# A change to a kernel

A Trainium2 kernel in raw Bass. Each change is traced through the code before it is run; then its result is given, and at the end why.

## The inputs

From the reference program:

~~~python
kernel_name = 'mk_xattn_seq_d2_seqx_r2_b4c051'
~~~

The reference program's inputs, by name, type and shape:

~~~text
x: float32 [4, 1024, 512]
ctx_1024: float32 [4, 64, 512]
L0_xattn_Wq_s: float32 [16, 512, 32]
L0_xattn_bq_s: float32 [16, 32]
L0_xattn_Wk_s: float32 [16, 512, 32]
L0_xattn_bk_s: float32 [16, 32]
L0_xattn_Wv_s: float32 [16, 512, 32]
L0_xattn_bv_s: float32 [16, 32]
L0_xattn_W1: float32 [512, 512]
L0_xattn_b1: float32 [512]
L0_xattn_g1: float32 [512]
L0_xattn_be1: float32 [512]
L0_xattn_Wq_c: float32 [16, 512, 32]
L0_xattn_bq_c: float32 [16, 32]
L0_xattn_Wk_c: float32 [16, 512, 32]
L0_xattn_bk_c: float32 [16, 32]
L0_xattn_Wv_c: float32 [16, 512, 32]
L0_xattn_bv_c: float32 [16, 32]
L0_xattn_W2: float32 [512, 512]
L0_xattn_b2: float32 [512]
L0_xattn_g2: float32 [512]
L0_xattn_be2: float32 [512]
L0_xattn_g3: float32 [512]
L0_xattn_be3: float32 [512]
L0_xattn_Wf1: float32 [512, 2048]
L0_xattn_bf1: float32 [2048]
L0_xattn_Wf2: float32 [2048, 512]
L0_xattn_bf2: float32 [512]
L1_xattn_Wt: float32 [512, 512]
L1_xattn_bt: float32 [512]
L1_xattn_Wv: float32 [512, 512]
L1_xattn_bv: float32 [512]
L1_xattn_Wg: float32 [512, 1024]
L1_xattn_bg: float32 [512]
L1_xattn_gamma: float32 [512]
L1_xattn_beta: float32 [512]
~~~

## The kernel

This version passes the check below. Parts that the changes do not touch are left out, as marked.

~~~python
import numpy as np
import concourse.bass as bass
from concourse import mybir
from contextlib import ExitStack
F32 = mybir.dt.float32
F32R = mybir.dt.float32r
BF16 = mybir.dt.bfloat16
ALU = mybir.AluOpType
ACT = mybir.ActivationFunctionType
AX = mybir.AxisListType.X
NB, T, C, H, DH = 4, 1024, 512, 16, 32
S = 64
KT = 4
EPS = 1e-5
SCALE = 1.0 / (DH ** -0.5)
NEG = -1e30
COLS = (("g1", 4), ("be1", 4), ("g2", 4), ("be2", 4), ("g3", 4), ("be3", 4), ("bq_s", 4), ("bk_s", 4), ("bv_s", 4),
        ("bq_c", 4), ("bk_c", 4), ("bf1", 16), ("bt", 4), ("bv1", 4))
class Signal:
    def __init__(self, sem, base=0):
        self.sem, self.base = sem, base
    def again(self, n):
        return Signal(self.sem, self.base + n)
# ... lines 24 to 26 left out
    def wait_ge(self, signal, n):
        n += signal.base
        if self.passed.get(id(signal.sem), 0) < n:
            self.passed[id(signal.sem)] = n
            self.e.wait_ge(signal.sem, n)
class Space:
    pass
# ... lines 34 to 60 left out
    e.matmul(dst, lh, rh, start=start, stop=False)
    e.matmul(dst, lh, rl, start=False, stop=False)
    return e.matmul(dst, ll, rh, start=False, stop=stop)
# ... lines 64 to 79 left out
def ln_times(b, qt, ld, lnT):
    d = 0.7 * (lnT - ld)
    out = [(ld, ("ld", b, qt))] + [(ld + (0.4 + 0.1 * i) * d, ("st", b, qt, i)) for i in range(2)]
    out += [(ld + 0.6 * d, ("va", b, qt)), (ld + 0.9 * d, ("rs", b, qt))]
    out += [(ld + (1.1 + 0.1 * i) * d, ("nm", b, qt, i)) for i in range(2)]
    for kp in range(2):
        at = lnT + 0.05 * kp
        out += [(at, ("lnT", b, qt, kp)), (at + 0.01, ("lnh", b, qt, kp)), (at + 0.03, ("lnl", b, qt, kp))]
    return out
def proj_times(g, c2, wq, start, end):
    out = [(start + (end - start) * k / 4, ("pj", g, c2, wq, k)) for k in range(KT)]
    return out + [(end, ("pjh", g, c2, wq)), (end + 0.03, ("pjl", g, c2, wq))]
# ... lines 92 to 101 left out
def attn_steps(g, c2):
# ... lines 103 to 108 left out
                yield ("pv", g, c2, j - 1), 800 * (512 - max(0, 128 * (j - 1 - 4 * c2))) / 512
# ... lines 110 to 132 stand in the diff
            at = (g - 1.8, g - 1.6, g - 1.4, g - 1.2)
# ... lines 134 to 141 stand in the diff
            end = g + (1 if c2 else cut)
# ... lines 143 to 214 left out
def program(nc, A, out):
    top = ExitStack()
    with top:
        sems = {}
        def sem(name):
            if name not in sems:
                sems[name] = Signal(top.enter_context(nc.semaphore(name)))
            return sems[name]
        def sb(ctx, name, shape, dt=F32):
            return ctx.enter_context(nc.sbuf_tensor(name, shape, dt))
        psum = top.enter_context(nc.psum_tensor("psum", [128, 8, 512], F32))
        bank = [psum[:, i, :] for i in range(8)]
        dram = lambda name, shape: nc.dram_tensor(name, shape, F32, kind="Internal").ap()
# ... lines 228 to 230 left out
        wh_d, wl_d = dram("wh_d", [C, C]), dram("wl_d", [C, C])
        vp_d, wvp_d, u_d = dram("vp_d", [NB, C]), dram("wvp_d", [NB, C]), dram("u_d", [NB, C])
        rs_d = dram("rs_d", [32, 4, 512])
        gb_d, cb_d = dram("gb_d", [1, C]), dram("cb_d", [NB, 1])
        x_d = A["x"].rearrange("b t c -> (b t) c")
        out_d = out.rearrange("b t c -> (b t) c")
        ident = sb(top, "ident", [128, 128])
        identb = sb(top, "identb", [128, 128], BF16)
        mask_ts = sb(top, "mask_ts", [128, 512], BF16)
        mask_st = sb(top, "mask_st", [128, 128], BF16)
        cols = sb(top, "cols", [128, 68])
        small = sb(top, "small", [128, 2, 128])
# ... lines 243 to 246 left out
        half = sb(top, "half", [128, 8])
        col_at, n = {}, 0
        for name, width in COLS:
            col_at[name] = n
            n += width
        def col(name, k, rows=slice(0, 128)):
            return cols[rows, col_at[name] + k:col_at[name] + k + 1]
        s_half, s_const, s_identb, d_cols, s_fence = sem("s_half"), sem("s_const"), sem("s_identb"), sem("d_cols"), sem("s_fence")
# ... lines 255 to 257 left out
        def stats_dve(e, w, xs, sm, s_ds, at, s_sq, sq_at, ready):
# ... lines 259 to 276 left out
            w.wait_ge(s_ds, at + 2 * nt + 4)
            e.tensor_scalar(u, u, -0.5, 1.5, ALU.mult, ALU.add).then_inc(s_ds.sem, 1)
            w.wait_ge(s_ds, at + 2 * nt + 5)
            e.tensor_tensor(r, r, u, ALU.mult).then_inc(s_ds.sem, 1)
        def stats_act(e, w, nt, sm, s_ds, at, s_sq):
            w.wait_ge(s_ds, at + 2 * nt + 1)
# ... lines 283 to 411 stand in the diff
        for s in O1:
            if s[0] == "lnT" or (s[0] == "vm" and s[3] == 0):
                Q.useA[s if s[0] == "lnT" else s[:3]] = len(Q.useA)
            if s[0] == "pj" and s[4] == 0:
                Q.useP[s[:4]] = len(Q.useP)
            if s[0] in ("mx", "mxT"):
# ... lines 418 to 422 left out
            if s[0] == "pv":
# ... lines 424 to 429 stand in the diff
        d_sa = sem("d_sa")
        d_cmp, d_rw, d_rs = sem("d_cmp"), sem("d_rw"), sem("d_rs")
        s_ones, s_set1, s_oh, s_wh1, s_wl1 = (sem(n) for n in ("s_ones", "s_set1", "s_oh", "s_wh1", "s_wl1"))
        s_bmm, s_bw = sem("s_bmm"), sem("s_bw")
        s_ds1, s_rs1, s_nrm, s_xh1, s_xl1 = (sem(n) for n in ("s_ds1", "s_rs1", "s_nrm", "s_xh1", "s_xl1"))
# ... lines 435 to 442 left out
        def bankA(u):
            return bank[BA[u % len(BA)]]
# ... lines 445 to 460 left out
        def freeM(w, u):
            if u >= len(BM):
                kind = Q.kindM[u - len(BM)]
                if kind[0] == "mx":
# ... lines 465 to 482 stand in the diff
                        w.wait_ge(s_bmm, 1)
# ... lines 484 to 499 stand in the diff
                                    Q.stage[2 * wq + part][:, ts].bitcast(F32)).then_inc(stk(par, wq, c2).sem, 16)
                elif s[0] == "f0":
                    f = s[1]
                    w.wait_ge(s_freeS, Q.useS["fin", f] + 1)
                    e.dma_start(cmp[f % 2], Q.esum[f % 2][0][0:128:32, :]).then_inc(d_cmp.sem, 16)
# ... lines 505 to 508 left out
                elif s[0] == "f2":
# ... lines 510 to 515 stand in the diff
                    (b, gg), c2 = divmod(f // 2, 4), f % 2
                    w.wait_ge(s_rec, f + 1)
# ... lines 518 to 524 stand in the diff
                            pattern=[[-1, 4], [0, 128]], channel_multiplier=1).then_inc(s_set1.sem, 1)
            w.wait_ge(s_set1, 2)
            for s in O1:
                if s[0] == "rs":
                    _, b, qt = s
                    n, sm = 4 * b + qt, small[:, qt % 2, :]
# ... lines 531 to 534 left out
                elif s[0] == "pv" and s[3]:
                    _, g, c2, j = s
                    off = max(0, 128 * (j - 4 * c2))
                    for i in range(4):
                        at = Q.slot[g, c2, j, i]
# ... lines 540 to 545 left out
                        e.tensor_tensor(es, es, er, ALU.add).then_inc(s_add.sem, 1)
# ... lines 547 to 560 stand in the diff
                    _, b, qt, kp = s
                    u = Q.useA[s]
                    freeA(w, u)
# ... lines 564 to 570 stand in the diff
                    b, gg = divmod(g, 4)
                    u = Q.useP["pj", g, c2, wq]
                    if k == 0:
                        freeP(w, u)
                    w.wait_ge(s_wl1, 4 * wq + 4)
# ... lines 576 to 581 left out
                elif s[0] == "mx":
                    _, g, r = s
                    ti, h0, per, c0, wd, diag = MAXU[r]
                    par, u = g % 2, Q.useM[s]
# ... lines 586 to 605 left out
                elif s[0] == "vm":
                    _, b, st, k = s
# ... lines 608 to 617 left out
                elif s[0] == "sc":
                    _, g, c2, j, i = s
                    par, off, u = g % 2, max(0, 128 * (j - 4 * c2)), Q.useS[s]
                    ps = bankS(u)
                    freeS(w, u)
# ... lines 623 to 629 stand in the diff
                        t = e.matmul(ps[:, off:off + 128], identb[:], mask_st[:], start=False, stop=True)
                    t.then_inc(s_fillS.sem, 1)
                elif s[0] == "pv":
                    _, g, c2, j = s
                    gg, nj, off = g % 4, 4 * c2 + 4, max(0, 128 * (j - 4 * c2))
                    for i in range(4):
# ... lines 636 to 641 stand in the diff
                                 start=j == 0, stop=j == nj - 1).then_inc(s_pv.sem, 1)
                elif s[0] == "fin":
# ... lines 644 to 648 left out
                    for i in range(4):
                        w.wait_ge(s_add, Q.slot[g, c2, 4 * c2 + 3, i] + 1)
# ... lines 651 to 659 stand in the diff
                        e.activation(Q.W["qkv"[j]][0][:, k, :], raw1(j)[:, k, :], ACT.Identity, bias=0.0,
                                     scale=col("g1", k)).then_inc(s_wh1.sem, 1)
                elif s[0] == "lnh":
                    _, b, qt, kp = s
                    u = Q.useA["lnT", b, qt, kp]
# ... lines 665 to 670 left out
                elif s[0] == "pjh":
                    _, g, c2, wq = s
# ... lines 673 to 675 left out
                    if g:
                        w.wait_ge(stk((g - 1) % 2, wq, c2), 48 * ((g - 1) // 2 + 1))
                    e.activation(Q.stage[2 * wq][:, 512 * c2:512 * c2 + 512], bankP(u), ACT.Identity,
                                 bias=col(("bq_s", "bk_s")[wq], g % 4), scale=1.0).then_inc(s_hi.sem, 1)
                elif s[0] == "tq":
                    _, g, c2, i = s
                    u = Q.useM["mxT", g, c2]
# ... lines 683 to 688 stand in the diff
                    _, b, st = s
                    u = Q.useA["vm", b, st]
                    w.wait_ge(s_fillA, u + 1)
                    if b:
                        w.wait_ge(s_pv, Q.pv[4 * b - 1, 1, st, 3] + 1)
                    e.activation(Q.v[:, st, :], bankA(u), ACT.Copy).then_inc(s_v.sem, 1)
                elif s[0] == "sc":
# ... lines 696 to 698 left out
                    if j:
                        at = Q.slot[g, c2, j, i]
                        dst = Q.er[:, at % 8, off:512]
                        if at >= 8:
                            w.wait_ge(s_add, at - 7)
                            w.wait_ge(s_pv, Q.pv[Q.slot_of[at - 8]] + 1)
                        else:
                            w.wait_ge(s_wl1, 12)
# ... lines 707 to 713 stand in the diff
                elif s[0] == "sao":
                    _, g, c2 = s
# ... lines 716 to 736 stand in the diff
                        w.wait_ge(s_wh1, 4 * j + k + 1)
                        e.scalar_tensor_tensor(Wl[:, k, :], raw1(j)[:, k, :], col("g1", k), Wh[:, k, :].bitcast(F32),
# ... lines 739 to 752 stand in the diff
                    _, b, qt = s
                    n, sm = 4 * b + qt, small[:, qt % 2, :]
                    w.wait_ge(s_ds1, 5 * n + 4)
                    e.tensor_scalar(sm[:, 96:98], sm[:, 64:68].rearrange("p (t a) -> p t a", a=2)[:, :, 1], EPS, None,
                                    ALU.add).then_inc(s_ds1.sem, 1)
# ... lines 758 to 764 stand in the diff
                    w.wait_ge(s_xh1, 8 * b + 2 * qt + kp + 1)
                    e.tensor_tensor(xl, bankA(u).rearrange("p (k t) -> p k t", k=2), xh.bitcast(F32),
                                    ALU.subtract).then_inc(s_xl1.sem, 1)
                elif s[0] == "pjl":
# ... lines 769 to 774 stand in the diff
                    _, g, r = s
                    ti, h0, per, c0, wd, diag = MAXU[r]
                    u, mx = Q.useM[s], Q.mx[:, g % 2, :]
# ... lines 778 to 780 left out
                    at = 4 * ti + h0 if diag else 32 + 4 * (ti - 4) + h0
# ... lines 782 to 789 left out
                elif s[0] == "mxm":
                    g = s[1]
                    mx = Q.mx[:, g % 2, :]
# ... lines 793 to 873 left out
            e.dma_start(R.ct[:], A["ctxT"].rearrange("(k p) n -> p k n", p=128)).then_inc(d_ct2.sem, 16)
# ... lines 875 to 1031 left out
                        e.activation(R.ah[:, k, :], R.sx[:, k, :], ACT.Identity, bias=col("bv_s", k), scale=1.0).then_inc(s_ah.sem, 1)
# ... lines 1033 to 1040 left out
                    e.activation(R.ys[k % 2][:], bank[u % 3], ACT.Identity, bias=col("be2", k), scale=col("g2", k)).then_inc(s_y2.sem, 1)
# ... lines 1042 to 1047 left out
                    e.activation(R.qh[c % 2][:, m, :], bank[u % 3], ACT.Identity, bias=col("bq_c", m), scale=1.0).then_inc(s_qh.sem, 1)
# ... lines 1049 to 1056 left out
                                     ACT.Identity, bias=col("bk_c", m, r), scale=1.0).then_inc(s_kh.sem, 1)
# ... lines 1058 to 1094 left out
                        e.scalar_tensor_tensor(R.al[:, k, :], R.sx[:, k, :], col("bv_s", k), R.ah[:, k, :].bitcast(F32),
                                               ALU.add, ALU.subtract).then_inc(s_al.sem, 1)
# ... lines 1097 to 1123 left out
                    e.scalar_tensor_tensor(R.ql[c % 2][:, m, :], bank[u % 3], col("bq_c", m), R.qh[c % 2][:, m, :].bitcast(F32),
                                           ALU.add, ALU.subtract).then_inc(s_ql.sem, 1)
# ... lines 1126 to 1132 left out
                        e.scalar_tensor_tensor(dl, bank[5 + u % 3][r, 0:256].rearrange("p (b s) -> p b s", s=S), col("bk_c", m, r),
                                               dh.bitcast(F32), ALU.add, ALU.subtract).then_inc(s_kl.sem, 1)
# ... lines 1135 to 1178 left out
        with ExitStack() as ctx:
# ... lines 1180 to 1188 left out
            F.bfb = sb(ctx, "bfb", [128, C])
# ... lines 1190 to 1197 stand in the diff
        s_ds3, s_sq3 = [s_ds1.again(80), sem("s_ds3")], [s_rcp.again(32), sem("s_sq3")]
        s_nm3, s_bx3 = [s_nrm.again(32), sem("s_nm3")], [s_add.again(len(Q.slot)), s_pv.again(len(Q.pv))]
        s_fill3, s_y3 = [s_fillA.again(64), s_fillM.again(720)], [s_xh1.again(32), s_red.again(688)]
        s_x3, s_r3 = [s_xl1.again(32), s_tq.again(128)], [s_hi.again(64), s_freeS.again(len(Q.useS))]
        s_h3, s_out3, s_o3 = [s_lo.again(64), s_rec.again(32)], [s_fillS.again(len(Q.useS)), sem("s_out3")], [
# ... lines 1203 to 1328 left out
                                 bias=col("be3", k), scale=col("g3", k)).then_inc(s_y3[p].sem, 1)
# ... lines 1330 to 1340 left out
                                     bias=col("bf1", m), scale=1.0).then_inc(s_r3[p].sem, 1)
# ... lines 1342 to 1428 left out
        G.use = {}
# ... lines 1430 to 1526 left out
        def dve4(e, w):
            for s in O4:
# ... lines 1529 to 1555 left out
                elif s[0] == "be":
# ... lines 1557 to 1559 left out
                    e.tensor_tensor(g[:], g[:], G.rows[:, 1, :], ALU.add).then_inc(s_be.sem, 1)
        block = top.enter_context(nc.Block())
        def run(e, phases):
# ... lines 1563 to 1585 stand in the diff
    from concourse import mybir as _mybir
    from concourse.bass_utils import run_bass_kernel_spmd as _run
    f = {k[9:] if k.startswith("L") else k: _np.asarray(a) for k, a in inputs.items() if not k.startswith("L1")}
    g = {k[9:]: _np.asarray(a) for k, a in inputs.items() if k.startswith("L1")}
    heads = lambda w: w.transpose(1, 0, 2).reshape(512, 512)
    column = lambda v: v.reshape(-1, 128).T
    lay = {"x": f["x"], "ctxT": f["ctx_1024"].reshape(256, 512).T}
    stacked = lambda w: w.reshape(-1, 4, 4, 32).transpose(0, 1, 3, 2).reshape(-1, 512)
    for s in "sc":
        for n in "qkv":
            lay[f"W{n}_{s}"] = heads(f[f"W{n}_{s}"])
            lay[f"b{n}_{s}"] = f[f"b{n}_{s}"].reshape(512)
# ... lines 1598 to 1610 stand in the diff
    nc = _bacc.Bacc("TRN2", target_bir_lowering=False, num_devices=1, dynamic_dma_scratch_size=1024)
    arrays, aps = {}, {}
    for n, a in lay.items():
        a = _np.ascontiguousarray(a)
# ... lines 1615 to 1620 left out
~~~

## The check

Each version is built for the chip and then run in the instruction-level simulator with its race detector on. The run must end, and the outputs must be finite and agree with the reference within bounds. A version can fail by a data race, a semaphore race, a deadlock, NaN or inf, wrong values, a read of memory that it has not written, or a refusal by the build. The simulator fills memory that was never written with NaN and refuses most reads of bytes that still belong to an earlier tile.

## Change 1, to the kernel above

~~~diff
--- before.py
+++ after.py
@@ -110,23 +110,38 @@
     yield ("none",), 200
 def order1():
     cut = 0.29
-    t = [(-2.5, ("wld", 0)), (-2.4, ("wld", 1)), (-2.05, ("wld", 2)), (-2.15, ("wh", 0)), (-1.95, ("wh", 1)), (-1.6, ("wh", 2))]
+    at0 = lambda us: us / 58 - 1.42
+    t = [(at0(a), s) for a, s in ((1.1, ("zld", 0)), (1.3, ("wld", 0)), (1.4, ("wld", 1)), (1.7, ("zld", 1)), (30, ("wld", 2)),
+                                  (21, ("wh", 0)), (26, ("wh", 1)), (48, ("wh", 2)), (34, ("zp",)), (78, ("oh1",)))]
+    for qt in range(4):
+        t += [(at0(a), s) for a, s in zip((1 + 0.25 * qt, *([(4, 4.2, 5, 6, 7, 7.1), (11, 11.2, 12, 13, 14, 14.1), (18, 18.2, 19, 20, 22, 22.2),
+                                                            (23, 23.2, 24, 25, 28, 28.2)][qt])),
+                                          (("ld", 0, qt), ("st", 0, qt, 0), ("st", 0, qt, 1), ("va", 0, qt), ("rs", 0, qt),
+                                           ("nm", 0, qt, 0), ("nm", 0, qt, 1)))]
+        for kp in range(2):
+            at = (8, 16, 31, 35)[qt] + 2.5 * kp
+            t += [(at0(at), ("lnT", 0, qt, kp)), (at0(at + 1), ("lnh", 0, qt, kp)), (at0(at + 2), ("lnl", 0, qt, kp))]
+    for u in range(13):
+        at = (14, 17, 20, 26)[u] if u < 4 else 40 + 0.8 * (u - 4) if u < 8 else 44 + 3 * (u - 8)
+        t += [(at0(at), ("z", u)), (at0(at + (5 if u == 2 else 2.5)), ("ze", u))]
+        if u < 4 or u in (8, 12):
+            t.append((at0(at + (6 if u == 2 else 4)), ("zo", u)))
     for b in range(NB):
         for qt in range(4):
-            if b == 0:
-                t += ln_times(0, qt, -2.55 if qt == 0 else -2.04 + 0.18 * qt, -1.95 + 0.18 * qt)
-            else:
+            if b:
                 t += ln_times(b, qt, 4 * b - 2.4 if qt == 0 else 4 * b - 2.16 + 0.225 * qt, 4 * b - 1.98 + 0.225 * qt)
         for st in range(8):
             if b == 0:
-                s, d = -1.32 + 0.07 * st + (0.15 if st > 3 else 0), 0.05
+                s, d = at0(54 + 3.2 * st), 0.05
             else:
                 s, d = 4 * b - 1 + cut + (1 - cut) * (st + 2.2) / 9, 0.057
             t += spread(s, s + d, [(("vm", b, st, k), 1) for k in range(KT)])
             t.append((s + d, ("ve", b, st)))
     for g in range(16):
         if g == 0:
-            at = (-1.66, -1.59, -1.1, -1.03)
+            at = [at0(a) for a in (26, 32, 41, 47)]
+        elif g == 1:
+            at = (-0.22, -0.13, -0.02, 0.08)
         elif g % 4 == 0:
             at = (g - 1.67, g - 1.5, g - 1.22, g - 1.11)
         else:
@@ -134,8 +149,8 @@
         for c2 in range(2):
             for wq in range(2):
                 n = 2 * c2 + wq
-                t += proj_times(g, c2, wq, at[n], at[n] + (0.05 if g == 0 else 0.07 if g % 4 == 0 else 0.15))
-                t.append((at[n] + 0.1 if g == 0 else g - 1 + 0.01 + 0.12 * n, ("stack", g, c2, wq)))
+                t += proj_times(g, c2, wq, at[n], at[n] + (0.05 if g < 2 else 0.07 if g % 4 == 0 else 0.15))
+                t.append((at[n] + 0.1 if g == 0 else max(at[n] + 0.2, g - 1 + 0.01 + 0.12 * n), ("stack", g, c2, wq)))
         t += spread(g - 0.75, g - 0.4, max_steps(g, 0)) + spread(g - 0.4, g + cut - 0.06, max_steps(g, 1))
         for c2 in range(2):
             t += spread(g + cut * c2, g + (1 if c2 else cut), attn_steps(g, c2))
@@ -283,129 +298,38 @@
             e.activation(sm[:, 112:112 + nt], sm[:, 96:96 + nt], ACT.Sqrt).then_inc(s_sq.sem, 1)
         def norm_dve(e, x, o, sm, i):
             return e.tensor_scalar(o, x, sm[:, 64 + 2 * i:65 + 2 * i], sm[:, 104 + i:105 + i], ALU.subtract, ALU.mult)
-        P = Space()
-        with ExitStack() as ctx:
-            P.wt = sb(ctx, "wt", [128, KT, C])
-            P.wg = sb(ctx, "wg", [128, 8, C])
-            P.wv = sb(ctx, "wv1", [128, KT, C])
-            P.wh = sb(ctx, "wh", [128, KT, C], F32R)
-            P.wl = sb(ctx, "wl", [128, KT, C], F32R)
-            P.ct = sb(ctx, "ct4", [128, KT, NB, S])
-            P.pl = sb(ctx, "pl", [128, KT, NB])
-            P.vcol = sb(ctx, "vcol", [128, KT, NB])
-            P.rows = sb(ctx, "rows", [NB, 2, C])
-            P.orow = [sb(ctx, f"orow{i}", [NB, C]) for i in range(4)]
-            P.ocb = sb(ctx, "ocb", [NB, 1])
-        bt = cols[:, col_at["bt"]:col_at["bt"] + 4]
-        d_rows, d_ct0, d_wv0, d_wt0, d_wg0, d_out0 = (sem(n) for n in ("d_rows", "d_ct0", "d_wv0", "d_wt0", "d_wg0", "d_out0"))
-        s_mm0, s_dve0, s_act0 = sem("s_mm0"), sem("s_dve0"), sem("s_act0")
-        def sp0(e, w):
-            for name, width in COLS:
-                e.dma_start(cols[:, col_at[name]:col_at[name] + width], A[name]).then_inc(d_cols.sem, 16)
-            for j, nm in enumerate(("bv1r", "bg")):
-                e.dma_start(P.rows[0:NB, j, :], A[nm].partition_broadcast(NB)).then_inc(d_rows.sem, 16)
-            e.dma_start(P.ct[:], A["ctxT"].rearrange("(k p) (b s) -> p k b s", p=128, s=S)).then_inc(d_ct0.sem, 16)
-            e.dma_start(P.wv[:], A["Wv1"].rearrange("(k p) n -> p k n", p=128)).then_inc(d_wv0.sem, 16)
-            e.dma_start(P.wt[:], A["Wt"].rearrange("(k p) n -> p k n", p=128)).then_inc(d_wt0.sem, 16)
-            e.dma_start(P.wg[:], A["Wg"].rearrange("(k p) n -> p k n", p=128)).then_inc(d_wg0.sem, 16)
-            w.wait_ge(s_dve0, 7)
-            e.dma_start(vp_d, P.orow[0][:]).then_inc(d_out0.sem, 16)
-            w.wait_ge(s_act0, 1)
-            e.dma_start(wvp_d, P.orow[1][:]).then_inc(d_out0.sem, 16)
-            w.wait_ge(s_act0, 2)
-            e.dma_start(u_d, P.orow[2][:]).then_inc(d_out0.sem, 16)
-            w.wait_ge(s_act0, 3)
-            e.dma_start(cb_d, P.ocb[:]).then_inc(d_out0.sem, 16)
-            w.wait_ge(s_dve0, 8)
-            e.dma_start(gb_d, P.orow[3][0:1, :]).then_inc(d_out0.sem, 16)
-            for m in range(4):
-                w.wait_ge(s_act0, 4 + m)
-                e.dma_start(wh_d[128 * m:128 * m + 128, :], P.wh[:, m, :].bitcast(F32)).then_inc(d_out0.sem, 16)
-                w.wait_ge(s_dve0, 9 + m)
-                e.dma_start(wl_d[128 * m:128 * m + 128, :], P.wl[:, m, :].bitcast(F32)).then_inc(d_out0.sem, 16)
-            w.wait_ge(d_out0, 16 * 13)
-            w.wait_ge(d_cols, 16 * len(COLS))
-        def pool0(e, w):
-            e.memset(half[:], -0.5).then_inc(s_half.sem, 1)
-            w.wait_ge(s_half, 1)
-            e.memset(ident[:], 0.0).then_inc(s_const.sem, 1)
-            w.wait_ge(s_const, 1)
-            e.affine_select(out=ident[:], in_=ident[:], compare_op=ALU.not_equal, fill=1.0, base=0,
-                            pattern=[[-1, 128]], channel_multiplier=1).then_inc(s_const.sem, 1)
-            e.memset(mask_ts[:], 0.0).then_inc(s_const.sem, 1)
-            e.memset(mask_st[:], 0.0).then_inc(s_const.sem, 1)
-            w.wait_ge(s_const, 3)
-            e.affine_select(out=mask_ts[:, 384:512], in_=mask_ts[:, 384:512], compare_op=ALU.is_ge, fill=NEG, base=0,
-                            pattern=[[-1, 128]], channel_multiplier=1).then_inc(s_const.sem, 1)
-            w.wait_ge(s_const, 4)
-            e.affine_select(out=mask_st[:], in_=mask_st[:], compare_op=ALU.is_ge, fill=NEG, base=0,
-                            pattern=[[1, 128]], channel_multiplier=-1).then_inc(s_const.sem, 1)
-        def pe0(e, w):
-            def native(u, m, n, lhs, rhs):
-                for k in range(KT):
-                    t = e.matmul(bank[u % 8][0:m, 0:n], lhs(k), rhs(k), start=k == 0, stop=k == 3)
-                t.then_inc(s_mm0.sem, 1)
-            w.wait_ge(d_wv0, 16)
-            w.wait_ge(s_dve0, 2)
-            for m in range(4):
-                native(m, 128, NB, lambda k: P.wv[:, k, 128 * m:128 * m + 128], lambda k: P.pl[:, k, :])
-            native(4, NB, C, lambda k: P.pl[:, k, :], lambda k: P.wv[:, k, :])
-            w.wait_ge(s_dve0, 6)
-            w.wait_ge(d_wt0, 16)
-            native(5, NB, C, lambda k: P.vcol[:, k, :], lambda k: P.wt[:, k, :])
-            w.wait_ge(d_wg0, 16)
-            native(6, NB, C, lambda k: P.vcol[:, k, :], lambda k: P.wg[:, 4 + k, :])
-            w.wait_ge(d_cols, 16 * len(COLS))
-            native(7, NB, 1, lambda k: P.vcol[:, k, :], lambda k: bt[:, k:k + 1])
-            native(8, 1, C, lambda k: bt[:, k:k + 1], lambda k: P.wg[:, k, :])
-            w.wait_ge(s_dve0, 7)
-            for m in range(4):
-                native(9 + m, 128, C, lambda k: P.wt[:, k, 128 * m:128 * m + 128], lambda k: P.wg[:, k, :])
-        def dve0(e, w):
-            w.wait_ge(s_const, 2)
-            e.tensor_copy(identb[:], ident[:]).then_inc(s_identb.sem, 1)
-            w.wait_ge(d_ct0, 16)
-            e.tensor_reduce(P.pl[:], P.ct[:], AX, ALU.add).then_inc(s_dve0.sem, 1)
-            w.wait_ge(s_dve0, 1)
-            e.tensor_scalar(P.pl[:], P.pl[:], 1.0 / S, None, ALU.mult).then_inc(s_dve0.sem, 1)
-            w.wait_ge(d_cols, 16 * len(COLS))
-            for m in range(4):
-                w.wait_ge(s_mm0, m + 1)
-                e.tensor_scalar(P.vcol[:, m, :], bank[m][:, 0:NB], col("bv1", m), None, ALU.add).then_inc(s_dve0.sem, 1)
-            w.wait_ge(d_rows, 32)
-            w.wait_ge(s_mm0, 5)
-            e.tensor_tensor(P.orow[0][:], bank[4][0:NB, :], P.rows[:, 0, :], ALU.add).then_inc(s_dve0.sem, 1)
-            w.wait_ge(s_mm0, 9)
-            e.tensor_tensor(P.orow[3][0:1, :], bank[0][0:1, :], P.rows[0:1, 1, :], ALU.add).then_inc(s_dve0.sem, 1)
-            for m in range(4):
-                w.wait_ge(s_act0, 4 + m)
-                e.tensor_tensor(P.wl[:, m, :], bank[1 + m], P.wh[:, m, :].bitcast(F32), ALU.subtract).then_inc(s_dve0.sem, 1)
-        def act0(e, w):
-            for u, dst, src in ((5, P.orow[1][:], bank[5][0:NB, :]), (6, P.orow[2][:], bank[6][0:NB, :]),
-                                (7, P.ocb[:], bank[7][0:NB, 0:1])):
-                w.wait_ge(s_mm0, u + 1)
-                e.activation(dst, src, ACT.Copy).then_inc(s_act0.sem, 1)
-            for m in range(4):
-                w.wait_ge(s_mm0, 10 + m)
-                e.activation(P.wh[:, m, :], bank[1 + m], ACT.Copy).then_inc(s_act0.sem, 1)
-        Q = Space()
+        Q, Z = Space(), Space()
         with ExitStack() as ctx:
             Q.W = {nm: (sb(ctx, f"w{nm}h", [128, KT, C], F32R), sb(ctx, f"w{nm}l", [128, KT, C], F32R)) for nm in "qkv"}
             Q.er = sb(ctx, "er", [128, 8, 512])
-            Q.xr = sb(ctx, "xr", [128, 2, 512])
             Q.xh = sb(ctx, "xh", [128, KT, T], F32R)
             Q.xl = sb(ctx, "xl", [128, KT, T], F32R)
             Q.v = sb(ctx, "v", [128, 8, C])
             Q.stage = [sb(ctx, f"stage{i}", [128, T], F32R) for i in range(4)]
-            Q.qs = [sb(ctx, f"qs{p}", [128, 4, T], F32R) for p in range(2)]
-            Q.ks = [sb(ctx, f"ks{p}", [128, 4, T], F32R) for p in range(2)]
+            Q.mx = sb(ctx, "mx", [128, 2, 48])
+            Q.qs = [sb(ctx, "qs0", [128, 4, T], F32R)]
+            Q.ks = [sb(ctx, "ks0", [128, 4, T], F32R)]
+            Z.pl = sb(ctx, "pl", [128, KT, NB])
+            Z.vcol = sb(ctx, "vcol", [128, KT, NB])
+            Z.ocb = sb(ctx, "ocb", [NB, 1])
+            with ExitStack() as early:
+                Z.wt = sb(early, "wt", [128, KT, C])
+                Z.wg = sb(early, "wg", [128, 8, C])
+                Z.wv = sb(early, "wv1", [128, KT, C])
+                Z.ct = sb(early, "ct4", [128, KT, NB, S])
+                Z.wh = sb(early, "wh", [128, 2, C], F32R)
+                Z.wl = sb(early, "wl", [128, 2, C], F32R)
+                Z.orow = [sb(early, f"orow{i}", [NB, C]) for i in range(4)]
+            Q.qs.append(sb(ctx, "qs1", [128, 4, T], F32R))
+            Q.ks.append(sb(ctx, "ks1", [128, 4, T], F32R))
+            Q.xr = sb(ctx, "xr", [128, 2, 512])
             Q.esum = [[sb(ctx, f"es{o}{i}", [128, 512]) for i in range(4)] for o in range(2)]
             Q.sao = [sb(ctx, f"sao{o}", [128, 512]) for o in range(2)]
             Q.rs = sb(ctx, "rs", [128, 512])
-            Q.mx = sb(ctx, "mx", [128, 2, 48])
         ones = sm4[:].rearrange("p b e -> p (b e)")
         cmp = [small[:, o, 24:40] for o in range(2)]
-        oh = Q.esum[0][0][96:100, 0:512].rearrange("p (i n) -> p i n", i=4)
+        oh = Q.stage[3][96:100, 0:512].bitcast(F32).rearrange("p (i n) -> p i n", i=4)
+        bt = cols[:, col_at["bt"]:col_at["bt"] + 4]
         BA, BP, BM, BS, BO = (0,), (1,), (2, 3), (4, 5, 6), 7
         O1 = order1()
         Q.useA, Q.useP, Q.useM, Q.useS, Q.slot, Q.pv = {}, {}, {}, {}, {}, {}
@@ -424,6 +348,10 @@
                 for i in range(4):
                     Q.pv[s[1:] + (i,)] = len(Q.pv)
         Q.kindA, Q.kindM, Q.slot_of = list(Q.useA), list(Q.useM), {at: k for k, at in Q.slot.items()}
+        d_rows, d_ct0, d_wv0, d_wt0, d_wg0, d_out0 = (sem(n) for n in ("d_rows", "d_ct0", "d_wv0", "d_wt0", "d_wg0", "d_out0"))
+        d_wg1, d_x0 = sem("d_bf"), [sem(f"d_fr{j}") for j in range(4)]
+        d_zm, d_oh1 = [sem("d_zm0"), sem("d_zm1")], sem("d_oh1")
+        s_mm0, s_dve0, s_act0 = sem("s_mm0"), sem("s_dve0"), sem("s_act0")
         d_raw1 = [sem("d_raw10"), sem("d_raw11")]
         d_x = [sem(f"d_x{i}") for i in range(2)]
         d_stk = {(par, w, c2): sem(f"d_stk{par}{w}{c2}") for par in range(2) for w in range(2) for c2 in range(2)}
@@ -465,18 +393,56 @@
                     w.wait_ge(s_red, len(MAXU) * kind[1] + kind[2] + 1)
                 else:
                     w.wait_ge(s_tq, 8 * kind[1] + 4 * kind[2] + 4)
+            elif u == 0:
+                w.wait_ge(s_bw, 2)
         def freeS(w, u):
             if u >= len(BS):
                 w.wait_ge(s_freeS, u - len(BS) + 1)
             else:
-                w.wait_ge(s_bw, 3)
+                w.wait_ge(s_dve0, 12)
+                w.wait_ge(s_act0, 7)
         def xn_ready(w, b, qt, k):
             w.wait_ge(s_xl1, 8 * b + 2 * qt + k // 2 + 1)
+        def early_done(w):
+            w.wait_ge(s_mm0, 13)
+            w.wait_ge(d_out0, 16 * 5)
+            for j in range(2):
+                w.wait_ge(d_zm[j], 64)
+        def x_rows(b, qt, i):
+            return Q.xr[:, i, :] if b else Q.v[:, 2 * qt + i, :]
         def raw1(j):
             return Q.er[:, 4 * (j % 2):4 * (j % 2) + 4, :]
         def sp1(e, w):
+            e.dma_start(cols[:], A["cols"]).then_inc(d_cols.sem, 16)
             for s in O1:
-                if s[0] == "wld":
+                if s == ("zld", 0):
+                    e.dma_start(Z.wt[:], A["Wt"].rearrange("(k p) n -> p k n", p=128)).then_inc(d_wt0.sem, 16)
+                    e.dma_start(Z.wg[:, 0:4, :], A["Wg"][0:C, :].rearrange("(k p) n -> p k n", p=128)).then_inc(d_wg0.sem, 16)
+                elif s == ("zld", 1):
+                    e.dma_start(Z.ct[:], A["ctxT"].rearrange("(k p) (b s) -> p k b s", p=128, s=S)).then_inc(d_ct0.sem, 16)
+                    e.dma_start(Z.wv[:], A["Wv1"].rearrange("(k p) n -> p k n", p=128)).then_inc(d_wv0.sem, 16)
+                    e.dma_start(Z.orow[0][:], A["bv1r"].partition_broadcast(NB)).then_inc(d_rows.sem, 16)
+                    e.dma_start(Z.orow[3][0:1, :], A["bg"].partition_broadcast(1)).then_inc(d_rows.sem, 16)
+                    e.dma_start(Z.wg[:, 4:8, :], A["Wg"][C:2 * C, :].rearrange("(k p) n -> p k n", p=128)).then_inc(d_wg1.sem, 16)
+                elif s == ("zo", 8):
+                    w.wait_ge(s_dve0, 11)
+                    e.dma_start(vp_d, Z.orow[0][:]).then_inc(d_out0.sem, 16)
+                elif s == ("zo", 12):
+                    for u, (dst, src) in enumerate(((wvp_d, Z.orow[1]), (u_d, Z.orow[2]), (cb_d, Z.ocb))):
+                        w.wait_ge(s_act0, u + 5)
+                        e.dma_start(dst, src[:]).then_inc(d_out0.sem, 16)
+                    w.wait_ge(s_dve0, 12)
+                    e.dma_start(gb_d, Z.orow[3][0:1, :]).then_inc(d_out0.sem, 16)
+                elif s[0] == "zo":
+                    m = s[1]
+                    w.wait_ge(s_dve0, m + 1)
+                    for dst, src in ((wh_d, Z.wh), (wl_d, Z.wl)):
+                        e.dma_start(dst[128 * m:128 * m + 128, :], src[:, m % 2, :].bitcast(F32)).then_inc(d_zm[m % 2].sem, 16)
+                elif s[0] == "oh1":
+                    early_done(w)
+                    w.wait_ge(s_oh, 8)
+                    e.dma_start(Q.ks[1][96:100, :, :].bitcast(F32), Q.ks[0][96:100, :, :].bitcast(F32)).then_inc(d_oh1.sem, 16)
+                elif s[0] == "wld":
                     j = s[1]
                     if j == 2:
                         w.wait_ge(s_wl1, 4)
@@ -484,16 +450,23 @@
                     e.dma_start(raw1(j), A[f"W{'qkv'[j]}_s"].rearrange("(k p) n -> p k n", p=128)).then_inc(d_raw1[j % 2].sem, 16)
                 elif s[0] == "ld":
                     _, b, qt = s
-                    if b or qt:
+                    r0 = b * T + qt * 256
+                    if b == 0:
+                        e.dma_start(Q.v[:, 2 * qt:2 * qt + 2, :],
+                                    x_d[r0:r0 + 256, :].rearrange("(i p) n -> p i n", p=128)).then_inc(d_x0[qt].sem, 16)
+                        continue
+                    early_done(w)
+                    if b > 1 or qt:
                         w.wait_ge(s_fillA, Q.useA[("lnT", b, qt - 1, 1) if qt else ("lnT", b - 1, 3, 1)] + 1)
                     for i in range(2):
-                        r0 = b * T + qt * 256 + i * 128
-                        e.dma_start(Q.xr[:, i, :], x_d[r0:r0 + 128, :]).then_inc(d_x[i].sem, 16)
+                        e.dma_start(Q.xr[:, i, :], x_d[r0 + 128 * i:r0 + 128 * i + 128, :]).then_inc(d_x[i].sem, 16)
                 elif s[0] == "stack":
                     _, g, c2, wq = s
                     par, ts = g % 2, slice(512 * c2, 512 * c2 + 512)
                     if g >= 2:
                         w.wait_ge(s_fillS, lastS(g - 2))
+                    elif g:
+                        early_done(w)
                     w.wait_ge(s_lo, 4 * g + 2 * c2 + wq + 1)
                     for r, part in enumerate(((0, 1, 0), (0, 0, 1))[wq]):
                         e.dma_start((Q.qs, Q.ks)[wq][par][32 * r:32 * r + 32, :, ts].bitcast(F32),
@@ -510,6 +483,7 @@
                     f = s[1]
                     w.wait_ge(d_rw, 16 * (f + 1))
                     w.wait_ge(d_sa, 16 * f)
+                    early_done(w)
                     e.dma_start(Q.rs[:], rs_d[f].unsqueeze(1).broadcast_to((4, 32, 512))).then_inc(d_rs.sem, 16)
                 elif s[0] == "f3":
                     f = s[1]
@@ -518,7 +492,23 @@
                     e.dma_start(sa_d[128 * gg:128 * gg + 128, b * T + c2 * 512:b * T + c2 * 512 + 512],
                                 Q.rs[:]).then_inc(d_sa.sem, 16)
             w.wait_ge(d_sa, 16 * 32)
+            w.wait_ge(d_oh1, 16)
         def pool1(e, w):
+            e.memset(half[:], -0.5).then_inc(s_half.sem, 1)
+            w.wait_ge(s_half, 1)
+            e.memset(ident[:], 0.0).then_inc(s_const.sem, 1)
+            w.wait_ge(s_const, 1)
+            e.affine_select(out=ident[:], in_=ident[:], compare_op=ALU.not_equal, fill=1.0, base=0,
+                            pattern=[[-1, 128]], channel_multiplier=1).then_inc(s_const.sem, 1)
+            e.memset(mask_ts[:], 0.0).then_inc(s_const.sem, 1)
+            e.memset(mask_st[:], 0.0).then_inc(s_const.sem, 1)
+            w.wait_ge(s_const, 3)
+            e.affine_select(out=mask_ts[:, 384:512], in_=mask_ts[:, 384:512], compare_op=ALU.is_ge, fill=NEG, base=0,
+                            pattern=[[-1, 128]], channel_multiplier=1).then_inc(s_const.sem, 1)
+            w.wait_ge(s_const, 4)
+            e.affine_select(out=mask_st[:], in_=mask_st[:], compare_op=ALU.is_ge, fill=NEG, base=0,
+                            pattern=[[1, 128]], channel_multiplier=-1).then_inc(s_const.sem, 1)
+            w.wait_ge(s_const, 6)
             e.memset(oh, 0.0).then_inc(s_set1.sem, 1)
             w.wait_ge(s_set1, 1)
             e.affine_select(out=oh, in_=oh, compare_op=ALU.not_equal, fill=-1.0, base=0,
@@ -547,14 +537,45 @@
         def pe1(e, w):
             w.wait_ge(s_const, 6)
             w.wait_ge(s_identb, 1)
+            native = {}
+            for m in range(4):
+                native[m] = 128, C, lambda k, m=m: Z.wt[:, k, 128 * m:128 * m + 128], lambda k: Z.wg[:, k, :]
+                native[4 + m] = 128, NB, lambda k, m=m: Z.wv[:, k, 128 * m:128 * m + 128], lambda k: Z.pl[:, k, :]
+            native[8] = NB, C, lambda k: Z.pl[:, k, :], lambda k: Z.wv[:, k, :]
+            native[9] = NB, C, lambda k: Z.vcol[:, k, :], lambda k: Z.wt[:, k, :]
+            native[10] = NB, C, lambda k: Z.vcol[:, k, :], lambda k: Z.wg[:, 4 + k, :]
+            native[11] = NB, 1, lambda k: Z.vcol[:, k, :], lambda k: bt[:, k:k + 1]
+            native[12] = 1, C, lambda k: bt[:, k:k + 1], lambda k: Z.wg[:, k, :]
             for s in O1:
-                if s[0] == "wh":
+                if s[0] == "z":
+                    u = s[1]
+                    m, n, lhs, rhs = native[u]
+                    if u < 4:
+                        w.wait_ge(d_wt0, 16)
+                        w.wait_ge(d_wg0, 16)
+                        if u == 3:
+                            w.wait_ge(s_dve0, 1)
+                    elif u < 9:
+                        w.wait_ge(d_wv0, 16)
+                        w.wait_ge(s_dve0, max(6, u))
+                    else:
+                        w.wait_ge(s_dve0, 10 if u < 11 else 11)
+                        if u == 12:
+                            w.wait_ge(s_act0, 5)
+                        w.wait_ge(d_wg1, 16)
+                        w.wait_ge(d_cols, 16)
+                    for k in range(KT):
+                        t = e.matmul(bank[4 + u % 3][0:m, 0:n], lhs(k), rhs(k), start=k == 0, stop=k == 3)
+                    t.then_inc(s_mm0.sem, 1)
+                elif s[0] == "wh":
                     j = s[1]
                     w.wait_ge(d_raw1[j % 2], 16 * (j // 2 + 1))
-                    w.wait_ge(d_cols, 16 * len(COLS))
+                    w.wait_ge(d_cols, 16)
+                    if j == 2:
+                        w.wait_ge(s_bw, 1)
                     for m in range(4):
                         for k in range(KT):
-                            t = e.matmul(bank[7 - j][:, m:m + 1], raw1(j)[:, k, 128 * m:128 * m + 128], col("be1", k),
+                            t = e.matmul(bank[(BO, BM[0], BO)[j]][:, m:m + 1], raw1(j)[:, k, 128 * m:128 * m + 128], col("be1", k),
                                          start=k == 0, stop=k == 3)
                     t.then_inc(s_bmm.sem, 1)
                 elif s[0] == "lnT":
@@ -564,7 +585,7 @@
                     w.wait_ge(s_nrm, 8 * b + 2 * qt + 2)
                     for n in range(4):
                         k, i = 2 * kp + n // 2, n % 2
-                        t = e.transpose(bankA(u)[:, 128 * n:128 * n + 128], Q.xr[:, i, 128 * k:128 * k + 128], ident[:])
+                        t = e.transpose(bankA(u)[:, 128 * n:128 * n + 128], x_rows(b, qt, i)[:, 128 * k:128 * k + 128], ident[:])
                     t.then_inc(s_fillA.sem, 1)
                 elif s[0] == "pj":
                     _, g, c2, wq, k = s
@@ -623,7 +644,9 @@
                     w.wait_ge(stk(par, 0, c2), 48 * (g // 2 + 1))
                     w.wait_ge(stk(par, 1, j // 4), 48 * (g // 2 + 1))
                     w.wait_ge(s_tq, 8 * g + 4 * c2 + i + 1)
-                    w.wait_ge(s_oh, 16)
+                    w.wait_ge(s_oh, 8)
+                    if par:
+                        w.wait_ge(d_oh1, 16)
                     t = e.matmul(ps[:, off:512], Q.ks[par][0:100, i, 128 * j:128 * j + 128],
                                  Q.qs[par][0:100, i, 512 * c2 + off:512 * c2 + 512], start=True, stop=j < 4 * c2)
                     if j >= 4 * c2:
@@ -636,6 +659,9 @@
                         w.wait_ge(s_freeS, Q.useS["sc", g, c2, j, i] + 1)
                         w.wait_ge(s_v, 8 * (g // 4) + j + 1)
                         w.wait_ge(s_sao, 2 * g + c2)
+                        w.wait_ge(s_bw, 3)
+                        w.wait_ge(s_dve0, 12)
+                        w.wait_ge(s_act0, 7)
                         src = Q.er[:, Q.slot[g, c2, j, i] % 8, :] if j else Q.esum[c2][i][:]
                         h = 128 * gg + 32 * i
                         e.matmul(bank[BO][32 * i:32 * i + 32, off:512], Q.v[:, j, h:h + 32], src[:, off:512],
@@ -651,9 +677,20 @@
                         t = e.matmul(bankS(u)[32 * i:32 * i + 32, :], ones, Q.esum[c2][i][:], start=True, stop=True)
                     t.then_inc(s_fillS.sem, 1)
         def act1(e, w):
-            w.wait_ge(d_cols, 16 * len(COLS))
+            w.wait_ge(d_cols, 16)
             for s in O1:
-                if s[0] == "wh":
+                if s[0] == "ze" and 9 <= s[1] <= 11:
+                    u = s[1]
+                    w.wait_ge(s_mm0, u + 1)
+                    dst, n = ((Z.orow[1], C), (Z.orow[2], C), (Z.ocb, 1))[u - 9]
+                    e.activation(dst[:], bank[4 + u % 3][0:NB, 0:n], ACT.Copy).then_inc(s_act0.sem, 1)
+                elif s[0] == "ze" and s[1] < 4:
+                    u = m = s[1]
+                    w.wait_ge(s_mm0, u + 1)
+                    if m >= 2:
+                        w.wait_ge(d_zm[m % 2], 32)
+                    e.activation(Z.wh[:, m % 2, :], bank[4 + u % 3], ACT.Copy).then_inc(s_act0.sem, 1)
+                elif s[0] == "wh":
                     j = s[1]
                     w.wait_ge(d_raw1[j % 2], 16 * (j // 2 + 1))
                     for k in range(KT):
@@ -683,6 +720,8 @@
                     w.wait_ge(s_fillM, u + 1)
                     if g >= 2:
                         w.wait_ge(s_fillS, lastS(g - 2))
+                    elif g:
+                        early_done(w)
                     e.activation(Q.qs[g % 2][96:100, i, 512 * c2:512 * c2 + 512], bankM(u)[96:100, :],
                                  ACT.Copy).then_inc(s_tq.sem, 1)
                 elif s[0] == "ve":
@@ -707,7 +746,7 @@
                             w.wait_ge(s_bmm, 3)
                     else:
                         dst = Q.esum[c2][i][:]
-                        w.wait_ge(s_oh, 16)
+                        early_done(w)
                         if n >= 2:
                             w.wait_ge(d_cmp, 16 * (n - 1))
                     e.activation(dst, bankS(u)[:, off:512], ACT.Exp, scale=SCALE).then_inc(s_freeS.sem, 1)
@@ -716,21 +755,45 @@
                     w.wait_ge(s_pv, Q.pv[g, c2, 4 * c2 + 3, 3] + 1)
                     if g:
                         w.wait_ge(s_rec, 2 * g + c2 - 1)
+                    early_done(w)
                     e.activation(Q.sao[c2][:], bank[BO], ACT.Copy).then_inc(s_sao.sem, 1)
                 elif s[0] == "fin":
                     u = Q.useS[s]
                     w.wait_ge(s_fillS, u + 1)
                     e.activation(Q.esum[s[1] % 2][0][:], bankS(u), ACT.Copy).then_inc(s_freeS.sem, 1)
         def dve1(e, w):
+            w.wait_ge(s_const, 2)
+            e.tensor_copy(identb[:], ident[:]).then_inc(s_identb.sem, 1)
             e.memset(ones, 1.0).then_inc(s_ones.sem, 1)
             w.wait_ge(s_set1, 2)
-            for p in range(2):
-                for q in range(8):
-                    e.tensor_copy(Q.ks[p][96:100, :, 128 * q:128 * q + 128], oh).then_inc(s_oh.sem, 1)
-            w.wait_ge(d_cols, 16 * len(COLS))
+            for q in range(8):
+                e.tensor_copy(Q.ks[0][96:100, :, 128 * q:128 * q + 128], oh).then_inc(s_oh.sem, 1)
+            w.wait_ge(d_cols, 16)
             w.wait_ge(s_const, 5)
             for s in O1:
-                if s[0] == "wh":
+                if s[0] == "zp":
+                    w.wait_ge(d_ct0, 16)
+                    e.tensor_reduce(Z.pl[:], Z.ct[:], AX, ALU.add).then_inc(s_dve0.sem, 1)
+                    w.wait_ge(s_dve0, 5)
+                    e.tensor_scalar(Z.pl[:], Z.pl[:], 1.0 / S, None, ALU.mult).then_inc(s_dve0.sem, 1)
+                elif s[0] == "ze" and 4 <= s[1] < 8:
+                    m = s[1] - 4
+                    w.wait_ge(s_mm0, m + 5)
+                    e.tensor_scalar(Z.vcol[:, m, :], bank[4 + (m + 4) % 3][:, 0:NB], col("bv1", m), None, ALU.add).then_inc(s_dve0.sem, 1)
+                elif s in (("ze", 8), ("ze", 12)):
+                    u = s[1]
+                    n, row = (NB, Z.orow[0][:]) if u == 8 else (1, Z.orow[3][0:1, :])
+                    w.wait_ge(d_rows, 32)
+                    w.wait_ge(s_mm0, u + 1)
+                    e.tensor_tensor(row, bank[4 + u % 3][0:n, :], row, ALU.add).then_inc(s_dve0.sem, 1)
+                elif s[0] == "ze" and s[1] < 4:
+                    u = m = s[1]
+                    w.wait_ge(s_act0, 1 + m)
+                    if m >= 2:
+                        w.wait_ge(d_zm[m % 2], 32)
+                    e.tensor_tensor(Z.wl[:, m % 2, :], bank[4 + u % 3], Z.wh[:, m % 2, :].bitcast(F32),
+                                    ALU.subtract).then_inc(s_dve0.sem, 1)
+                elif s[0] == "wh":
                     j = s[1]
                     Wh, Wl = Q.W["qkv"[j]]
                     for k in range(KT):
@@ -739,14 +802,17 @@
                                                ALU.mult, ALU.subtract).then_inc(s_wl1.sem, 1)
                     w.wait_ge(s_bmm, j + 1)
                     at = col_at[("bq_s", "bk_s", "bv_s")[j]]
-                    e.tensor_tensor(cols[:, at:at + 4], bank[7 - j][:, 0:4], cols[:, at:at + 4], ALU.add).then_inc(s_bw.sem, 1)
+                    e.tensor_tensor(cols[:, at:at + 4], bank[(BO, BM[0], BO)[j]][:, 0:4], cols[:, at:at + 4], ALU.add).then_inc(s_bw.sem, 1)
                 elif s[0] == "st":
                     _, b, qt, i = s
                     n, sm = 4 * b + qt, small[:, qt % 2, :]
-                    w.wait_ge(d_x[i], 16 * (n + 1))
+                    if b:
+                        w.wait_ge(d_x[i], 16 * (n - 3))
+                    else:
+                        w.wait_ge(d_x0[qt], 16)
                     if n >= 2:
                         w.wait_ge(s_rs1, n - 1)
-                    e.bn_stats(sm[:, 6 * i:6 * i + 6], Q.xr[:, i, :]).then_inc(s_ds1.sem, 1)
+                    e.bn_stats(sm[:, 6 * i:6 * i + 6], x_rows(b, qt, i)).then_inc(s_ds1.sem, 1)
                     w.wait_ge(s_ds1, 5 * n + 2 * i + 1)
                     e.bn_aggr(sm[:, 64 + 2 * i:66 + 2 * i], sm[:, 6 * i:6 * i + 6]).then_inc(s_ds1.sem, 1)
                 elif s[0] == "va":
@@ -758,7 +824,7 @@
                 elif s[0] == "nm":
                     _, b, qt, i = s
                     w.wait_ge(s_rs1, 4 * b + qt + 1)
-                    norm_dve(e, Q.xr[:, i, :], Q.xr[:, i, :], small[:, qt % 2, :], i).then_inc(s_nrm.sem, 1)
+                    norm_dve(e, x_rows(b, qt, i), x_rows(b, qt, i), small[:, qt % 2, :], i).then_inc(s_nrm.sem, 1)
                 elif s[0] == "lnl":
                     _, b, qt, kp = s
                     u, xh, xl = Q.useA["lnT", b, qt, kp], *(q[:, 2 * kp:2 * kp + 2, 256 * qt:256 * qt + 256] for q in (Q.xh, Q.xl))
@@ -769,6 +835,7 @@
                     _, g, c2, wq = s
                     u, ts = Q.useP["pj", g, c2, wq], slice(512 * c2, 512 * c2 + 512)
                     w.wait_ge(s_hi, 4 * g + 2 * c2 + wq + 1)
+                    w.wait_ge(s_oh, 8)
                     e.scalar_tensor_tensor(Q.stage[2 * wq + 1][:, ts], bankP(u), col(("bq_s", "bk_s")[wq], g % 4),
                                            Q.stage[2 * wq][:, ts].bitcast(F32), ALU.add, ALU.subtract).then_inc(s_lo.sem, 1)
                 elif s[0] == "mx":
@@ -1190,8 +1257,8 @@
             F.raw = [sb(ctx, f"fw{i}", [128, 1024]) for i in range(4)]
             F.wvb = [sb(ctx, f"wvb{i}", [128, C]) for i in range(2)]
         O3 = order3()
-        d_bf, d_cb, d_wvb = sem("d_bf"), sem("d_cb"), [sem(f"d_wvb{b}") for b in range(NB)]
-        d_fr = [sem(f"d_fr{j}") for j in range(4)]
+        d_bf, d_cb, d_wvb = d_wg1.again(16), sem("d_cb"), [sem(f"d_wvb{b}") for b in range(NB)]
+        d_fr = [d_x0[j].again(16) for j in range(4)]
         d_fx = [[sem(f"d_fx{p}{i}") for i in range(2)] for p in range(2)]
         d_fs = [[sem(f"d_fs{p}{i}") for i in range(2)] for p in range(2)]
         s_wh3, s_wl3, s_ag, s_rt, s_rtp, s_rta, s_rw = (sem(n) for n in ("s_wh3", "s_wl3", "s_ag", "s_rt", "s_rtp", "s_rta", "s_rw"))
@@ -1563,23 +1630,23 @@
             w = Waits(e)
             for k, phase in enumerate(phases):
                 phase(e, w)
-                if k < 4:
+                if k < 3:
                     fence(e, w, k)
         @block.tensor
         def _(e):
-            run(e, (pe0, pe1, pe2, pe3, pe4))
+            run(e, (pe1, pe2, pe3, pe4))
         @block.scalar
         def _(e):
-            run(e, (act0, act1, act2, act3, act4))
+            run(e, (act1, act2, act3, act4))
         @block.vector
         def _(e):
-            run(e, (dve0, dve1, dve2, dve3, dve4))
+            run(e, (dve1, dve2, dve3, dve4))
         @block.gpsimd
         def _(e):
-            run(e, (pool0, pool1, pool2, pool3, pool4))
+            run(e, (pool1, pool2, pool3, pool4))
         @block.sync
         def _(e):
-            run(e, (sp0, sp1, sp2, sp3, sp4))
+            run(e, (sp1, sp2, sp3, sp4))
 def kernel(**inputs):
     import numpy as _np
     import concourse.bacc as _bacc
@@ -1598,13 +1665,13 @@
     for n in "qk":
         lay[f"W{n}_s"] = stacked(lay[f"W{n}_s"])
         lay[f"b{n}_s"] = stacked(lay[f"b{n}_s"])
-    for n in ("bq_s", "bk_s", "bv_s", "bq_c", "bk_c"):
-        lay[n] = column(lay[n])
-    for n in ("g1", "be1", "g2", "be2", "g3", "be3", "bf1"):
-        lay[n] = column(f[n])
+    vec = {n: lay.pop(n) for n in ("bq_s", "bk_s", "bv_s", "bq_c", "bk_c")}
+    vec.update({n: f[n] for n in ("g1", "be1", "g2", "be2", "g3", "be3", "bf1")})
+    vec.update({"bt": g["bt"], "bv1": g["bv"]})
+    lay["cols"] = _np.concatenate([column(vec[n]) for n, _ in COLS], axis=1)
     for n in ("W1", "W2", "Wf1", "Wf2", "b1", "b2", "bf2"):
         lay[n] = f[n]
-    lay["bt"], lay["bv1"], lay["bv1r"] = column(g["bt"]), column(g["bv"]), g["bv"]
+    lay["bv1r"] = g["bv"]
     lay["Wt"], lay["Wv1"], lay["Wg"] = g["Wt"], g["Wv"].T, g["Wg"].T
     for n in ("bg", "gamma", "beta"):
         lay[n] = g[n]
~~~

### Trace

1. Hunks in order.
   - `order1`: new step times through `at0`, new steps `zld`, `zp`, `z`, `ze`, `zo`, `oh1`; batch-0 LN, `vm`, g=0 and g=1 projections and the g=0 stacks move.
   - Allocation: phase 0 is gone. `Z.wt..Z.orow` sit in a closed inner stack under `qs1`, `ks1`, `xr`, `esum`; `pl`, `vcol`, `ocb` are permanent; `oh` moves to `Q.stage[3]`.
   - Semaphores: `d_wg1` ("d_bf"), `d_x0` ("d_fr*"), `d_zm`, `d_oh1`.
   - `freeM`, `freeS`, `early_done`: new guards; `x_rows` returns `Q.xr` or, for batch 0, `Q.v`.
   - SP, Pool, PE, ACT, DVE streams take over phase 0's work; banks 4 to 6 for `z`, banks 7, 2, 7 for `wh`.
   - Phase 3 rebases `d_bf`, `d_fr`; `run` has three fences; the host packs `cols`.

2. `s_dve0` counts. DVE meets `ze0..3` at 16.5, 19.5, 25, 28.5 µs: values 1 to 4. `zp` at 34 gives 5 and 6, and its own wait `s_dve0, 5` fits. `ze4..7` at 42.5 to 44.9 give 7 to 10, `ze8` at 46.5 gives 11, `ze12` at 58.5 gives 12. ACT: `ze0..3` give 1 to 4, `ze9..11` give 5 to 7. These match `freeS` and the SP waits `u + 5`, 11 and 12.

3. Banks `4 + u % 3`. z3 reuses bank 4 of z0 and waits `s_dve0` 1, which follows ACT's read too since DVE waits `s_act0, 1 + m`. z4, z5, z6 follow z1, z2, z3 and wait 6. z7 reuses bank 5 of z4: 7. z8 reuses bank 6 of z5: 8. z9 and z10 follow z6 and z7: 10. z11 follows z8: 11. z12 follows z9: `s_act0` 5. First `sc` units wait 12 and 7. No reader and writer share a bank unordered.

4. `wh` banks. j=0 in bank 7, j=1 in bank 2, j=2 in bank 7 after `s_bw` 1. M unit 0 in bank 2 waits `s_bw` 2; `pv` on bank 7 waits `s_bw` 3. Closed.

5. Double buffer `Z.wh`, `Z.wl`: m=2 and m=3 wait `d_zm[m % 2]` 32 on ACT and DVE. The two DMAs of m=0 give exactly 32, and those of m=2 are issued only after `s_dve0` 3. Both increments are needed to reach 32, so no ambiguous sum. The Trainium skill's DMA page warns about two in-flight DMAs sharing a semaphore when a partial count satisfies a wait; here every wait takes the full total (32, 64, `d_out0` 80, `d_rows` 32).

6. Overlay. Could a late buffer be written while an early one is live? `early_done` demands `s_mm0` 13, all five `d_out0` and both `d_zm` 64. `ct` was read before z8; `orow` leaves by DMA; input DMAs were waited on by consumers ordered before these. First writers: stack g=1, `tq` g=1, `xr` `ld` b=1, exp j=0 into `esum`, `sao`, `rs`, and the `ks[1]` one-hot DMA each call it. Pool's `es` adds have part of their waits left out; the visible `es` accumulation requires exp output. `Z.ocb`, `pl`, `vcol` are outside the overlay.

7. One-hot rows. `oh` is in stage[3] columns 0:512 of rows 96 to 99. The only overwriter in the printed lines is `pjl` with wq=1, which waits `s_oh, 8`. `ks[0]` gets 8 copies, `ks[1]` one DMA after `s_oh` 8; odd `sc` waits `d_oh1` 16. Stack DMAs touch rows below 96, so no overlap.

8. x in `Q.v` for batch 0. Tile qt lies in v slots 2qt, 2qt+1; `bn_stats` waits `d_x0[qt]`. Does `ve(0, st)` overwrite x early? It waits `s_fillA, u + 1` with u beyond all eight batch-0 `lnT` units (last at 37.5 µs, first `vm` at 54). The Trainium skill's TensorE page says matmuls complete in program order, so the transposes have read. Batch 1: n=4 waits `d_x` 16*(4-3)=16; n=15 waits 192, twelve loads. Right.

9. Deadlock. Every engine follows O1, so only waits on a later step matter. lnT(0,3,0) at 35 reuses bank 0 after lnl(0,2,1) at 35.5. DVE between those times has no printed step that needs a later PE step (`pjl` is at 36.6). z7 at 42.4 needs ze4 at 42.5, which needs only z4 at 40; a `mx` step falling in that 0.1 µs would lock PE and DVE, as DVE would wait for a `mx` behind z7. The `max_steps` lines are left out; the window of g=0, c2=0 is 38.9 to 59.2 µs for few units, so a hit is possible but narrow.

10. Remaining order. Stacks for g=0 at 31.8, 37.8, 46.8, 52.8 µs precede the M windows at 38.9 and 59.2, and their `pjl` at 30.6, 36.6, 45.6, 51.6. `wld 2` at 30 needs `s_wl1` 4 from step 21. For g=1 the `pjl` times -0.14, -0.05, 0.06, 0.16 precede the next `pj` at -0.13, -0.02, 0.08 and g=2's 0.2. Stacks at 0.01, 0.13, 0.25, 0.37 follow, with M from 0.25 (c2=0) and 0.6 (c2=1). SP's zo12 at 60 µs (-0.385) precedes every `early_done` caller on SP, and z12 at 56 precedes PE's first `sc` at 0. No cycle.

11. Space. W 49152, er 16384, xh+xl 32768, v 16384, stage 16384, mx 384, qs0+ks0 32768, pl+vcol+ocb 132: 164356 bytes. Early adds 8192+16384+8192+4096+4096+4096+8192 = 53248; late adds 16384+16384+4096+16384+4096+2048 = 59392, the larger. Total 223748. Printed globals 512+256+1024+256+272+1024+32 = 3376 give 227124. With 229376 less the 1024 scratch, at most about 1,200 bytes remain for left-out small tensors. Growth over the old layout is only 132 bytes plus padding; printed lines show no overflow.

12. Host and rebasing. COLS sums to 24+20+16+4+4 = 68, the width of `cols`; `vec` holds all 14 names, with `bq_s` and `bk_s` taken after stacking. `d_bf` got 16 and is based at 16; each `d_fr` likewise. Totals of `s_mm0` 13, `s_dve0` 12, `s_act0` 7 equal the old ones. `d_x` and `s_oh` totals fall, and no printed later use depends on them. Fence steps 0 to 2 match four phases.

13. Weighing. No fault is established. The riskiest access is the late tensors over phase-0 buffers, closed by `early_done`'s `w.wait_ge(d_out0, 16 * 5)` with `s_mm0` 13. The residual risks are the narrow z7/ze4 inversion against left-out `mx` times, and the tight space. The expected result is a pass.

Verdict before the run: it passes the check (chance of passing: 80 in 100).

### Result

The version passed the check. It also gave the right result on a Trainium2 chip.

## Why change 1 passed

A near version failed with a data race:

~~~text
PsumBankConflict: PSUM bank conflict (core 0): DVE READ(psum) and the earlier PE WRITE(psum) both use PSUM bank 7, partitions 0-31, and nothing orders them: the earlier instruction is PE instruction #54 and engine DVE is only synchronized with PE instructions through #44.
Prior Instruction I-117 :  PE Matmult out=[dt.float32@psum_set+3590:[[4096, 128], [1, 1]]] in=[dt.float32@cols_set+5:[[68, 128], [1, 1]], dt.float32@er_set+2816:[[4096, 128], [1, 128]]] start_tensor_calc=False stop_tensor_calc=False tile_size=(128, 128) tile_position=(0, 0) 
[cut]
~~~

From that version to this one:

~~~diff
--- before.py
+++ after.py
@@ -394,4 +394,6 @@
                 else:
                     w.wait_ge(s_tq, 8 * kind[1] + 4 * kind[2] + 4)
+            elif u == 0:
+                w.wait_ge(s_bw, 2)
         def freeS(w, u):
             if u >= len(BS):
@@ -556,5 +558,5 @@
                     elif u < 9:
                         w.wait_ge(d_wv0, 16)
-                        w.wait_ge(s_dve0, 8 if u == 8 else 6)
+                        w.wait_ge(s_dve0, max(6, u))
                     else:
                         w.wait_ge(s_dve0, 10 if u < 11 else 11)
@@ -570,7 +572,9 @@
                     w.wait_ge(d_raw1[j % 2], 16 * (j // 2 + 1))
                     w.wait_ge(d_cols, 16)
+                    if j == 2:
+                        w.wait_ge(s_bw, 1)
                     for m in range(4):
                         for k in range(KT):
-                            t = e.matmul(bank[BO][:, 4 * j + m:4 * j + m + 1], raw1(j)[:, k, 128 * m:128 * m + 128], col("be1", k),
+                            t = e.matmul(bank[(BO, BM[0], BO)[j]][:, m:m + 1], raw1(j)[:, k, 128 * m:128 * m + 128], col("be1", k),
                                          start=k == 0, stop=k == 3)
                     t.then_inc(s_bmm.sem, 1)
@@ -799,5 +803,5 @@
                     w.wait_ge(s_bmm, j + 1)
                     at = col_at[("bq_s", "bk_s", "bv_s")[j]]
-                    e.tensor_tensor(cols[:, at:at + 4], bank[BO][:, 4 * j:4 * j + 4], cols[:, at:at + 4], ALU.add).then_inc(s_bw.sem, 1)
+                    e.tensor_tensor(cols[:, at:at + 4], bank[(BO, BM[0], BO)[j]][:, 0:4], cols[:, at:at + 4], ALU.add).then_inc(s_bw.sem, 1)
                 elif s[0] == "st":
                     _, b, qt, i = s
~~~

The riskiest place is `wh` in a phase where banks 4 to 6 now serve `z`. PE accumulates a bias correction that DVE then reads.

The near version put all three `j` in bank 7, at columns `4 * j + m`. Its message names the PE write at psum offset 3590 = 7*512 + 6, so column 6: j=1, m=2. The operands `er_set+2816` and `cols_set+5` agree (j=1, m=2, k=1). That matmul is the tenth of j=1's sixteen, so PE instruction #44 comes just before the first of them. A DVE synchronized only through #44 fits the j=0 `tensor_tensor` into `cols`, which waits only for `s_bmm` 1, and nothing held back PE's j=1 matmuls. Disjoint columns do not help. By the Trainium skill's PSUM page two engines must be kept apart by bank and quadrant, and the message applies the same rule.

This version uses `bank[(BO, BM[0], BO)[j]]`, so j=1 writes bank 2 while DVE may read bank 7. `if j == 2: w.wait_ge(s_bw, 1)` holds the return to bank 7 until DVE has read j=0. `elif u == 0: w.wait_ge(s_bw, 2)` holds the first M unit off bank 2, and `pv` waits for `s_bw` 3 before it takes bank 7. The kernel before the change was protected by `bank[7 - j]`, one bank per j.

The diff also closes a second gap, which the message does not report: `max(6, u)` makes z7 wait for `s_dve0` 7, so DVE has read z4's result in bank 5 before PE writes there again. The near version waited only for 6.

The trace in hindsight. The forecast was right. Step 4 decided it: it lists bank 7, 2, 7 and the waits `s_bw` 1, 2 and 3. The near version lacked the separate bank for j=1 and the waits for `s_bw` 1 and 2; its `pv` already waited for 3. Step 3 has the wait of z7 for 7, which the near version also lacked. The recounts agree: `s_mm0` 13, `s_dve0` 12, `s_act0` 7, 80 on `d_out0`, 12 loads per `d_x`, 227124 bytes.

Step 9 rested on the left-out `max_steps`: a `mx` on DVE between 42.4 and 42.5 µs would have locked z7 against `ze4`. The pass settles that no such deadlock occurs. Step 11 left at most about 1,200 bytes for tensors in left-out lines, and the pass settles that they fit. Step 6 left part of Pool's waits open; the simulator's race detector found nothing there.

To carry over. When small matmul results are moved into a phase that runs alongside other work, check each PSUM bank for a PE write to one column range while another engine reads a different range of the same bank and quadrant. Then find the wait that orders each reuse of the bank.
